# Chunk resets of the state scan moved from the PSUM decay tiles into delta, with the matching semaphore rework, two more hC products on the vector engine, and the x1T evacuation moved to the scalar engine

A Trainium2 kernel in raw Bass, reviewed for correctness before it was run.

## The reference

~~~python
import numpy as np
import jax
import jax.numpy as jnp
def _softmax(x, axis=-1):
    return jax.nn.softmax(x, axis=axis)
def _gelu(x):
    return jax.nn.gelu(x, approximate=True)
def _silu(x):
    return jax.nn.silu(x)
def _sigmoid(x):
    return jax.nn.sigmoid(x)
def _layernorm(x, axis=-1, eps=1e-05):
    m = jnp.mean(x, axis=axis, keepdims=True)
    v = jnp.var(x, axis=axis, keepdims=True)
    return (x - m) / jnp.sqrt(v + eps)
def _scatter_add(tgt, idx, src, axis=0):
    return tgt.at[idx].add(src)
def _segment_sum(src, seg, n):
    return jax.ops.segment_sum(src, seg, n)
kernel_name = 'mk_decoder_postln_d1_seqx_r4_25ef60'
def setup_inputs(seed: int=0):
    np.random.seed(seed)
    _w = jnp.asarray
    def _rec_inputs():
        import jax
        import jax.numpy as jnp
        _rk = jax.random.key(seed)
        x = -0.0002928 + 1 * jax.random.normal(jax.random.fold_in(_rk, 1), (32, 256, 256), jnp.float32)
        _lenS = 256 - jax.random.randint(jax.random.fold_in(_rk, 7), (32,), 0, max(1, 256 // 4) + 1, jnp.int32)
        _lenS2 = 256 - jax.random.randint(jax.random.fold_in(_rk, 8), (32,), 0, max(1, 256 // 4) + 1, jnp.int32)
        _ctx_1024P = jax.random.normal(jax.random.fold_in(_rk, 11), (32, 16, 256), jnp.float32)
        _ctx_1024c = jax.random.dirichlet(jax.random.fold_in(_rk, 511), 0.3 * jnp.ones((16,), jnp.float32), (32, 256))
        _ctx_1024t = jnp.einsum('bsk,bkd->bsd', _ctx_1024c, _ctx_1024P)
        _ctx_1024t = _ctx_1024t * jax.lax.rsqrt(jnp.mean(jnp.square(_ctx_1024t)) + 1e-12) * 0.953939
        ctx_1024 = -1.39393e-06 + 0.999914 * (_ctx_1024t + 0.3 * jax.random.normal(jax.random.fold_in(_rk, 611), (32, 256, 256), jnp.float32))
        return (x, ctx_1024)
    x, ctx_1024 = _rec_inputs()
    def _L0_attn_setup():
        import jax, jax.numpy as jnp
        import numpy as np
        CHUNK = 64
        key = jax.random.key(seed)
        ks = jax.random.split(key, 8)
        d_model, d_inner, n_state, dt_rank, k = (256, 512, 16, 64, 3)
        B, L = (2, 256)
        s = 0.02
        return {'x': jax.random.normal(ks[0], (B, L, d_model), jnp.float32), 'W_in': jax.random.normal(ks[1], (2 * d_inner, d_model), jnp.float32) * s, 'b_in': jnp.zeros((2 * d_inner,), jnp.float32), 'conv_w': jax.random.normal(ks[2], (d_inner, 1, k), jnp.float32) * s, 'conv_b': jnp.zeros((d_inner,), jnp.float32), 'W_x': jax.random.normal(ks[3], (dt_rank + 2 * n_state, d_inner), jnp.float32) * s, 'W_dt': jax.random.normal(ks[4], (d_inner, dt_rank), jnp.float32) * s, 'b_dt': jnp.zeros((d_inner,), jnp.float32), 'A_log': jax.random.normal(ks[5], (d_inner, n_state), jnp.float32), 'W_out': jax.random.normal(ks[6], (d_model, d_inner), jnp.float32) * s, 'b_out': jnp.zeros((d_model,), jnp.float32)}
    _L0_attn_all = _L0_attn_setup()
    _L0_attn_in = {k: v for k, v in _L0_attn_all.items() if k in ('W_in', 'b_in', 'conv_w', 'conv_b', 'W_x', 'W_dt', 'b_dt', 'A_log', 'W_out', 'b_out')}
    del _L0_attn_all
    def _L0_xattn_setup():
        import jax, jax.numpy as jnp
        import numpy as np
        D_MODEL = 256
        N_HEADS = 16
        D_K = D_MODEL // N_HEADS
        key = jax.random.key(seed)
        ks = jax.random.split(key, 11)
        B, S = (2, 512)
        scale = 1.0 / np.sqrt(D_MODEL)
        return {'query': jax.random.normal(ks[0], (B, S, D_MODEL), jnp.float32), 'key': jax.random.normal(ks[1], (B, S, D_MODEL), jnp.float32), 'value': jax.random.normal(ks[2], (B, S, D_MODEL), jnp.float32), 'w_q': jax.random.normal(ks[3], (D_MODEL, D_MODEL), jnp.float32) * scale, 'b_q': jnp.zeros((D_MODEL,), jnp.float32), 'w_k': jax.random.normal(ks[4], (D_MODEL, D_MODEL), jnp.float32) * scale, 'b_k': jnp.zeros((D_MODEL,), jnp.float32), 'w_v': jax.random.normal(ks[5], (D_MODEL, D_MODEL), jnp.float32) * scale, 'b_v': jnp.zeros((D_MODEL,), jnp.float32), 'w_o': jax.random.normal(ks[6], (D_MODEL, D_MODEL), jnp.float32) * scale, 'b_o': jnp.zeros((D_MODEL,), jnp.float32)}
    _L0_xattn_all = _L0_xattn_setup()
    _L0_xattn_in = {k: v for k, v in _L0_xattn_all.items() if k in ('w_q', 'b_q', 'w_k', 'b_k', 'w_v', 'b_v', 'w_o', 'b_o')}
    del _L0_xattn_all
    def _L0_ffn_setup():
        import jax, jax.numpy as jnp
        import numpy as np
        D_MODEL = 256
        D_FF = 704
        N_EXPERTS = 8
        key = jax.random.key(seed)
        k_in, k1, k2, k3 = jax.random.split(key, 4)
        scale = 0.02
        inputs = jax.random.normal(k_in, (4, N_EXPERTS * 512, D_MODEL), dtype=jnp.float32)
        w1 = jax.random.normal(k1, (N_EXPERTS, D_MODEL, D_FF), dtype=jnp.float32) * scale
        w3 = jax.random.normal(k3, (N_EXPERTS, D_MODEL, D_FF), dtype=jnp.float32) * scale
        w2 = jax.random.normal(k2, (N_EXPERTS, D_FF, D_MODEL), dtype=jnp.float32) * scale
        return {'inputs': inputs, 'w1': w1, 'w3': w3, 'w2': w2}
    _L0_ffn_all = _L0_ffn_setup()
    _L0_ffn_in = {k: v for k, v in _L0_ffn_all.items() if k in ('w1', 'w3', 'w2')}
    del _L0_ffn_all
    return {'x': x, 'ctx_1024': ctx_1024, 'L0_attn_W_in': _L0_attn_in['W_in'], 'L0_attn_b_in': _L0_attn_in['b_in'], 'L0_attn_conv_w': _L0_attn_in['conv_w'], 'L0_attn_conv_b': _L0_attn_in['conv_b'], 'L0_attn_W_x': _L0_attn_in['W_x'], 'L0_attn_W_dt': _L0_attn_in['W_dt'], 'L0_attn_b_dt': _L0_attn_in['b_dt'], 'L0_attn_A_log': _L0_attn_in['A_log'], 'L0_attn_W_out': _L0_attn_in['W_out'], 'L0_attn_b_out': _L0_attn_in['b_out'], 'L0_xattn_w_q': _L0_xattn_in['w_q'], 'L0_xattn_b_q': _L0_xattn_in['b_q'], 'L0_xattn_w_k': _L0_xattn_in['w_k'], 'L0_xattn_b_k': _L0_xattn_in['b_k'], 'L0_xattn_w_v': _L0_xattn_in['w_v'], 'L0_xattn_b_v': _L0_xattn_in['b_v'], 'L0_xattn_w_o': _L0_xattn_in['w_o'], 'L0_xattn_b_o': _L0_xattn_in['b_o'], 'L0_ffn_w1': _L0_ffn_in['w1'], 'L0_ffn_w3': _L0_ffn_in['w3'], 'L0_ffn_w2': _L0_ffn_in['w2']}
def reference(x, ctx_1024, L0_attn_W_in, L0_attn_b_in, L0_attn_conv_w, L0_attn_conv_b, L0_attn_W_x, L0_attn_W_dt, L0_attn_b_dt, L0_attn_A_log, L0_attn_W_out, L0_attn_b_out, L0_xattn_w_q, L0_xattn_b_q, L0_xattn_w_k, L0_xattn_b_k, L0_xattn_w_v, L0_xattn_b_v, L0_xattn_w_o, L0_xattn_b_o, L0_ffn_w1, L0_ffn_w3, L0_ffn_w2):
    import jax
    import jax.numpy as jnp
    def _L0_attn_ref(x, W_in, b_in, conv_w, conv_b, W_x, W_dt, b_dt, A_log, W_out, b_out):
        import jax, jax.numpy as jnp
        import numpy as np
        CHUNK = 64
        Bsz, L, _ = x.shape
        d_inner, n_state = A_log.shape
        dt_rank = W_dt.shape[1]
        k = conv_w.shape[-1]
        xr = x @ W_in.T + b_in
        xc, res = jnp.split(xr, 2, axis=-1)
        h = jnp.transpose(xc, (0, 2, 1))
        h = jax.lax.conv_general_dilated(h, conv_w, window_strides=(1,), padding=[(k - 1, 0)], dimension_numbers=('NCH', 'OIH', 'NCH'), feature_group_count=d_inner)
        h = h + conv_b[None, :, None]
        u = jax.nn.silu(jnp.transpose(h, (0, 2, 1)))
        xp = u @ W_x.T
        dlt, Bm, Cm = jnp.split(xp, [dt_rank, dt_rank + n_state], axis=-1)
        delta = jax.nn.softplus(dlt @ W_dt.T + b_dt)
        A = -jnp.exp(A_log)
        dA = jnp.exp(jnp.einsum('bld,dn->bldn', delta, A))
        dBu = jnp.einsum('bld,bln,bld->bldn', delta, Bm, u)
        nc = L // CHUNK
        dA_c = dA.reshape(Bsz, nc, CHUNK, d_inner, n_state).transpose(2, 0, 1, 3, 4)
        dBu_c = dBu.reshape(Bsz, nc, CHUNK, d_inner, n_state).transpose(2, 0, 1, 3, 4)
        C_c = Cm.reshape(Bsz, nc, CHUNK, n_state).transpose(2, 0, 1, 3)
        def step(carry, inp):
            a, bu, c = inp
            carry = a * carry + bu
            y = jnp.einsum('bkdn,bkn->bkd', carry, c)
            return (carry, y)
        init = jnp.zeros((Bsz, nc, d_inner, n_state), x.dtype)
        _, ys = jax.lax.scan(step, init, (dA_c, dBu_c, C_c))
        y = ys.transpose(1, 2, 0, 3).reshape(Bsz, L, d_inner)
        y = y * jax.nn.silu(res)
        return y @ W_out.T + b_out
    def _L0_xattn_ref(query, key, value, w_q, b_q, w_k, b_k, w_v, b_v, w_o, b_o):
        import jax, jax.numpy as jnp
        import numpy as np
        D_MODEL = 256
        N_HEADS = 16
        D_K = D_MODEL // N_HEADS
        B, S, _ = query.shape
        def proj(x, w, b):
            y = jnp.einsum('bsd,ed->bse', x, w) + b
            return y.reshape(B, -1, N_HEADS, D_K).transpose(0, 2, 1, 3)
        q = proj(query, w_q, b_q)
        k = proj(key, w_k, b_k)
        v = proj(value, w_v, b_v)
        scores = jnp.einsum('bhqd,bhkd->bhqk', q, k) / np.sqrt(D_K)
        attn = jax.nn.softmax(scores, axis=-1)
        out = jnp.einsum('bhqk,bhkd->bhqd', attn, v)
        out = out.transpose(0, 2, 1, 3).reshape(B, S, D_MODEL)
        out = jnp.einsum('bsd,ed->bse', out, w_o) + b_o
        return out
    def _L0_ffn_ref(inputs, w1, w3, w2):
        import jax, jax.numpy as jnp
        import numpy as np
        D_MODEL = 256
        D_FF = 704
        N_EXPERTS = 8
        B, T, D = inputs.shape
        E = w1.shape[0]
        C = T // E
        x = inputs.reshape(B, E, C, D)
        gate = jnp.einsum('becd,edf->becf', x, w1)
        up = jnp.einsum('becd,edf->becf', x, w3)
        h = jax.nn.silu(gate) * up
        out = jnp.einsum('becf,efd->becd', h, w2)
        return out.reshape(B, T, D)
    x = _layernorm(x + _L0_attn_ref(x, L0_attn_W_in, L0_attn_b_in, L0_attn_conv_w, L0_attn_conv_b, L0_attn_W_x, L0_attn_W_dt, L0_attn_b_dt, L0_attn_A_log, L0_attn_W_out, L0_attn_b_out), axis=-1)
    x = _layernorm(x + _L0_xattn_ref(x, ctx_1024, ctx_1024, L0_xattn_w_q, L0_xattn_b_q, L0_xattn_w_k, L0_xattn_b_k, L0_xattn_w_v, L0_xattn_b_v, L0_xattn_w_o, L0_xattn_b_o), axis=-1)
    x = _layernorm(x + _L0_ffn_ref(x, L0_ffn_w1, L0_ffn_w3, L0_ffn_w2), axis=-1)
    return x
_drawn_inputs = setup_inputs
def setup_inputs(seed=0):
    import zlib
    import numpy as np
    out = dict(_drawn_inputs(seed))
    spreads = {'L0_attn_b_in': (0.0, 0.8),
     'L0_attn_conv_b': (0.0, 0.8),
     'L0_attn_b_dt': (0.0, 0.8),
     'L0_attn_b_out': (0.0, 0.1),
     'L0_xattn_b_q': (0.0, 0.405),
     'L0_xattn_b_k': (0.0, 0.8),
     'L0_xattn_b_v': (0.0, 0.1),
     'L0_xattn_b_o': (0.0, 0.1)}
    factors = {'L0_attn_W_in': 8.0,
     'L0_attn_conv_w': 8.0,
     'L0_attn_W_x': 8.0,
     'L0_attn_W_dt': 8.0,
     'L0_attn_A_log': 8.0,
     'L0_attn_W_out': 8.0}
    for name, (base, spread) in spreads.items():
        noise = np.random.default_rng([zlib.crc32(name.encode()), seed]).standard_normal(out[name].shape)
        drawn = base * np.exp(spread * noise) if base else spread * noise
        out[name] = jnp.asarray(drawn.astype(out[name].dtype))
    for name, factor in factors.items():
        out[name] = (out[name] * factor).astype(out[name].dtype)
    return out
~~~

## The kernel before

This version passed the check below.

Parts that the change does not touch are left out, as marked.

~~~python
import math
from contextlib import ExitStack
import numpy as np
import concourse.bass as bass
from concourse import mybir
F32 = mybir.dt.float32
F32R = mybir.dt.float32r
ALU = mybir.AluOpType
ACT = mybir.ActivationFunctionType
AX = mybir.AxisListType
P = 128
B, L, D = 32, 256, 256
DI, NS, RANK, TAPS = 512, 16, 64, 3
CH = 64
NCH = L // CH
ND = DI // P
KD = D // P
TT = L // P
H, DK = 16, 16
HG = 4
NG = H // HG
SK = 96
E, FF = 8, 704
FT = (FF + P - 1) // P
FL = FF - (FT - 1) * P
FU = FF + 2 * FL
EC = L // E
ET = B * EC
EJ = ET // P
ND_PS = 4
EPS = 1e-5
CT = 32
NU = DI // CT
QS = 4
NDA = 3
NB = 3
NH = 7
RP = 4
HC_DVE = [(1, 0), (1, 1), (4, 1), (5, 0), (5, 1), (6, 1), (8, 0), (9, 1), (10, 0), (10, 1), (14, 1)]
HC_POOL = [t for t in range(NU) if (t, 0) not in HC_DVE or (t, 1) not in HC_DVE]
NPROB = 5
NX = 4
BC = 2 * P
ARENA = (NH + NB + 4 + RP) * QS * L
EXP_LN = "natural_log_exp_and_others"
SLOTS = 16
O_CONV = 1
O_GATE = 2
O_SILU = 9
O_XP = 9
O_DT = 10
O_SP = 10
O_REP = 13
O_SCAN = 17
O_OUT = 36
O_N1 = 40
O_K = 31
O_X1T = 40
O_Q = 43
O_V = 44
O_LD = 48
O_S = 48
O_MT = 52
O_E = 57
O_PV = 61
O_ON = 63
O_ONT = 78
O_OF = 80
O_N2 = 82
O_X2T = 94
LATE_S = (B - 2) * H + 2
LATE_ST = (B - 2) * H - 6
# ... lines 73 to 106 left out
class Shared:
    def __init__(self, nc, ctx, io, x2_dram, x2T_dram):
        self.io, self.x2_dram, self.x2T_dram = io, x2_dram, x2T_dram
        self.ident = ctx.enter_context(nc.sbuf_tensor("ident", [P, P], F32))
        self.arena = ctx.enter_context(nc.sbuf_tensor("arena", [P, ARENA], F32))
# ... lines 112 to 115 left out
        self.x, self.xT, self.w13_in, self.w2_in = ([ctx.enter_context(nc.semaphore(f"{n}_loaded_{i}")) for i in range(2)]
                                           for n in ("x2", "x2T", "w13", "w2"))
        self.x2_st = [ctx.enter_context(nc.semaphore(f"x2_stored_{i}")) for i in range(2)]
        self.x2T_st = ctx.enter_context(nc.semaphore("x2T_stored"))
        self.last = ctx.enter_context(nc.semaphore("last_columns_ready"))
# ... lines 121 to 144 left out
def mixers(nc, io, x2_dram, scratch, shared):
    q_dram, k_dram, m_dram, d_dram, w_dram, bc_dram = scratch
    with ExitStack() as ctx:
        def sb(name, shape, dt=F32):
            return ctx.enter_context(nc.sbuf_tensor(name, shape, dt))
        def sem(name):
            return ctx.enter_context(nc.semaphore(name))
# ... lines 152 to 188 left out
        m_rows = sb("m_rows", [HG * TT, 2, 2, P], F32R)
        probs = sb("probs", [P, NPROB, TT, L])
        oT = sb("oT", [P, 2, L])
        rsum = sb("rsum", [P, TT, HG])
        on = sb("on", [P, TT, D])
        onT = x1T
        x2T = sb("x2T_batch", [P, KD, L])
        def bank(name, shape):
            return ctx.enter_context(nc.psum_tensor(name, shape, F32))
        dA = [bank(f"dA_ps{i}", [P, 2, NCH, CH]) for i in range(NDA)]
        y_ps = bank("y_ps", [P, L + P])
        a_ps = bank("a_ps", [P, 2, L])
        f_ps = bank("f_ps", [P, 2, L])
        s_ps = bank("s_ps", [P, TT, L])
        st_ps = bank("st_ps", [P, TT, L])
        def scores_bank(n):
            spare = dA[0][:].rearrange("p q c t -> p q (c t)")
            return spare if n >= LATE_S and n % 2 else s_ps[:]
        def scores_T_bank(n):
            spare = dA[1][:].rearrange("p q c t -> p q (c t)")
            return spare if n >= LATE_ST and n % 2 else st_ps[:]
        s_conv_ld, s_bias_ld = sem("conv_weights_loaded"), sem("bias_loaded")
        s_const = sem("weights_loaded")
        s_front = sem("front_weights_loaded")
        s_const_p = sem("const_set_pool")
        s_const_v = sem("const_set_dve")
        s_const_a = sem("const_set_act")
        s_xT, s_ctxT, s_xtok = sem("xT_loaded"), sem("ctxT_loaded"), sem("x_tok_loaded")
        s_conv_mm, s_conv = sem("conv_done"), sem("conv_evacuated")
        s_gate_mm, s_gate = sem("gate_done"), sem("gate_evacuated")
        s_gsilu, s_u = sem("gate_silu_done"), sem("u_ready")
        s_xp_mm, s_xp = sem("x_proj_done"), sem("x_proj_evacuated")
        s_bc_st = sem("bc_in_dram")
        s_bc = [sem(f"bc_replicated_{i}") for i in range(2)]
        s_dt_mm, s_delta, s_w = sem("dt_proj_done"), sem("delta_ready"), sem("w_ready")
        s_d_st, s_w_st = sem("delta_in_dram"), sem("w_in_dram")
        s_rep = [sem(f"delta_w_replicated_{i}") for i in range(NU // 4)]
        s_dA, s_dBu = sem("dA_ready"), sem("dBu_ready")
        s_scan, s_scan_v = [sem(f"half_{i}_scanned") for i in range(2)], sem("scan_done_in_psum")
        s_hC, s_hC_v = sem("hC_done_pool"), sem("hC_done_dve")
        s_sum = sem("states_summed")
        s_g = sem("gated")
        s_out_mm = sem("out_proj_done")
        s_r1, s_st1, s_mv1, s_ln1 = sem("residual1"), sem("stats1"), sem("moments1"), sem("ln1_steps")
        s_x1 = sem("x1_ready")
        s_x1T_mm, s_x1T = sem("x1T_transposed"), sem("x1T_ready")
        s_q_mm, s_q_hi, s_q_lo = sem("q_done"), sem("q_high"), sem("q_low")
        s_k_mm, s_k_hi, s_k_lo = sem("k_done"), sem("k_high"), sem("k_low")
# ... lines 237 to 252 left out
        odd = h[:, 3, 0, 0:1]
        rows, row_scales = (h[:, i].rearrange("p q t -> p (q t)")[:, 0:BC + 2 * L] for i in (1, 2))
        bias_parts = [(odd, "odd"), (rows, "rows"), (row_scales, "row_scales"), (a_neg[:], "a_log")]
        front_weights = [(w_x[:], "w_x"), (w_dt[:], "w_dt"), (w_gate[:], "w_gate")]
        weights = [
            (sel[:], "sel"), (w_out[:], "w_out"),
            (w_k[:], "w_k"), (ident[:], "ident"), (w_q[:], "w_q"), (w_v[:], "w_v"), (w_o[:], "w_o"),
        ]
        N_WEIGHTS = len(weights)
        N_ROWS = 3 + NDA
        N_CONV = 5 + NDA + TAPS * KD
        N_SET = N_CONV + 2
        STACK_DMAS = 9
        X2_DMAS = P // EC
        block = ctx.enter_context(nc.Block())
        @block.sync
        def _(sp):
            for tile, name in bias_parts:
                sp.dma_start(tile, io[name]).then_inc(s_bias_ld, 16)
            sp.dma_start(w_xc.rearrange("p q t -> p (q t)"), io["w_xc"]).then_inc(s_conv_ld, 16)
            sp.dma_start(conv_rows, io["conv_rows"].partition_broadcast(P)).then_inc(s_conv_ld, 16)
            def load_weights():
                for tile, name in front_weights:
                    sp.dma_start(tile, io[name]).then_inc(s_front, 16)
                sp.wait_ge(s_const_v, N_SET)
                for tile, name in weights:
                    sp.dma_start(tile, io[name]).then_inc(s_const, 16)
                sp.wait_ge(s_const_p, 4)
            def load_x(b):
                src = of_batch(io["xT"], b)
                wait_all(sp, (s_conv_mm, ND, b.back(1), ND), (s_gate_mm, ND, b.back(1), ND))
                sp.dma_start(xT[:, :, TAPS - 1:], src).then_inc(s_xT, 16)
                if not b.back(1):
                    load_weights()
            def bc_load(b):
                wait_all(sp, (s_bc_st, 16, b, 16), (s_hC, len(HC_POOL), b.back(2), len(HC_POOL)),
                         (s_hC_v, len(HC_DVE), b.back(2), len(HC_DVE)))
                rows = bc_dram[b.par].rearrange("(j a q) t -> j (a q t)", j=4, a=2)
                for j in range(4):
                    dst = bc_r[CT * j:CT * (j + 1), b.par].rearrange("p a q t -> p (a q t)")
                    sp.dma_start(dst, rows[j].partition_broadcast(CT)).then_inc(s_bc[b.par], 16)
            def delta_store(b):
                wait_all(sp, (s_delta, 2, b, 2), *[(s, 128, b.back(2), 128) for s in s_rep])
                sp.dma_start(d_dram[b.par], delta[:].rearrange("p k t -> p (k t)")).then_inc(s_d_st, 16)
            def w_store(b):
                wait_all(sp, (s_w, 1, b, 1), *[(s, 128, b.back(2), 128) for s in s_rep])
                sp.dma_start(w_dram[b.par], u[:].rearrange("p k t -> p (k t)")).then_inc(s_w_st, 16)
            def replicate(part):
                def piece(b):
                    n = b.value(NU // RP, part)
                    cols = slice(RP * L * part, RP * L * (part + 1))
                    wait_all(sp, (s_d_st, 16, b, 16), (s_w_st, 16, b, 16))
                    if n >= 2:
                        sp.wait_ge(s_dA, 2 * RP * (n - 1))
                        sp.wait_ge(s_dBu, RP * (n - 1))
                    for tile, dram in ((delta_r, d_dram), (w_r, w_dram)):
                        src = dram[b.par].rearrange("(i s) c -> i (s c)", s=4)[:, cols]
                        for j in range(4):
                            dst = tile[CT * j:CT * (j + 1), n % 2].rearrange("p g t -> p (g t)")
                            sp.dma_start(dst, src).then_inc(s_rep[part], 16)
                return piece
            def load_x_tok(b):
# ... lines 315 to 386 left out
            sp.wait_ge(s_m_dram, 16 * B * NG)
            sp.wait_ge(s_d_st, 16 * B)
            sp.wait_ge(s_w_st, 16 * B)
            sp.wait_ge(s_bc_st, 16 * B)
        @block.gpsimd
        def _(pool):
            nc.gpsimd.memset(k_st[4 * DK:SK].bitcast(F32), 0.0).then_inc(s_const_p, 1)
            pool.wait_ge(s_const_p, 1)
            nc.gpsimd.memset(q_st[4 * DK:SK].bitcast(F32), 0.0).then_inc(s_const_p, 1)
            pool.wait_ge(s_const_p, 2)
            nc.gpsimd.memset(v[:], 1.0).then_inc(s_const_p, 1)
            pool.wait_ge(s_const_p, 3)
            nc.gpsimd.memset(k_st[4 * DK:4 * DK + 2].bitcast(F32), 1.0).then_inc(s_const_p, 1)
            pool.wait_ge(s_const_v, N_SET)
            def w_piece(b):
                pool.wait_ge(s_delta, b.value(2, 2))
                pool.wait_ge(s_xp_mm, b.value(1, 1))
                pool.tensor_tensor(u[:], u[:], delta[:], ALU.mult).then_inc(s_w, 1)
            def dBu_piece(t):
                def piece(b):
                    n = b.value(NU, t)
                    pool.wait_ge(s_rep[t // 4], b.value(128, 128))
                    pool.wait_ge(s_bc[b.par], b.same_parity(64))
                    if n >= NB:
                        pool.wait_ge(s_scan[1], n - NB + 1)
                    pool.tensor_tensor(dBu[:, n % NB], w_r[:, n // RP % 2, t % RP].unsqueeze(1).to_broadcast([P, QS, L]),
                                       bc_r[:, b.par, 0], ALU.mult).then_inc(s_dBu, 1)
                return piece
            def hC_piece(t):
                def piece(b):
                    n = b.value(NU, t)
                    halves = [half for half in range(2) if (t, half) not in HC_DVE]
                    states = slice(2 * halves[0], 2 * halves[-1] + 2)
                    pool.wait_ge(s_scan[halves[-1]], n + 1)
                    pool.tensor_tensor(h[:, n % NH, states], h[:, n % NH, states], bc_r[:, b.par, 1, states],
                                       ALU.mult).then_inc(s_hC, 1)
                return piece
            run_steps([
# ... lines 425 to 429 left out
        def _(act):
            nc.scalar.preload_act_table_set(EXP_LN)
            act.wait_ge(s_bias_ld, 16 * len(bias_parts))
            act.wait_ge(s_const_v, N_ROWS)
            nc.scalar.activation(bias[:], rows, ACT.Copy).then_inc(s_const_a, 1)
            nc.scalar.activation(a_neg[:], a_neg[:], ACT.Exp).then_inc(s_const_a, 1)
            def conv_evac(half):
                def piece(b):
                    act.wait_ge(s_conv_mm, b.value(ND, 2 * half + 2))
                    if b.back(1):
                        act.wait_ge(s_w_st, b.back(1).value(16, 16))
                    nc.scalar.activation(u[:, 2 * half:2 * half + 2], a_ps[:], ACT.Copy).then_inc(s_conv, 1)
                return piece
            def gate_evac(half):
                def piece(b):
                    act.wait_ge(s_gate_mm, b.value(ND, 2 * half + 2))
                    if b.back(2):
                        act.wait_ge(s_g, b.back(2).value(ND, 2 * half + 2))
                    nc.scalar.activation(gate[:, b.par, 2 * half:2 * half + 2], f_ps[:], ACT.Copy).then_inc(s_gate, 1)
                return piece
            def silu_gate(b):
# ... lines 451 to 469 left out
            def xp_evac(b):
                act.wait_ge(s_xp_mm, b.value(1, 1))
                if b.back(1):
                    act.wait_ge(s_dt_mm, b.back(1).value(ND, ND))
                    act.wait_ge(s_bc_st, b.back(1).value(16, 16))
                nc.scalar.activation(xp[0:RANK + 2 * NS], a_ps[0:RANK + 2 * NS, 0, :], ACT.Copy).then_inc(s_xp, 1)
            def softplus(b):
                if not b.back(1):
                    act.wait_ge(s_const_v, N_SET)
                    act.wait_ge(s_const_p, 4)
                if b.back(1):
                    act.wait_ge(s_w, b.back(1).value(1, 1))
                    act.wait_ge(s_d_st, b.back(1).value(16, 16))
                for half, ps in enumerate((a_ps, f_ps)):
                    act.wait_ge(s_dt_mm, b.value(ND, 2 * half + 2))
                    nc.scalar.activation(delta[:, 2 * half:2 * half + 2], ps[:], ACT.Softplus).then_inc(s_delta, 1)
                nc.scalar.preload_act_table_set(EXP_LN)
            def decay(t, half):
                def piece(b):
                    n = b.value(2 * NU, 2 * t + half)
                    act.wait_ge(s_rep[t // 4], b.value(128, 128))
                    if n >= NDA:
                        act.wait_ge(s_scan[(n - NDA) % 2], (n - NDA) // 2 + 1)
                    for q in range(2):
                        last = nc.scalar.activation(
                            dA[n % NDA][:, q, :, 1:],
                            delta_r[:, n // (2 * RP) % 2, t % RP].rearrange("p (c t) -> p c t", t=CH)[:, :, 1:],
                            ACT.Exp, scale=a_neg[:, t, 2 * half + q:2 * half + q + 1])
                    last.then_inc(s_dA, 1)
                return piece
            def norm(i, s_mv, s_steps, s_x):
                def piece(b):
                    act.wait_ge(s_mv, b.value(TT, TT))
                    nc.scalar.activation(rstd[:, i], mv[:, i, :, 1], ACT.Ln, bias=eps).then_inc(s_steps, 1)
                    act.wait_ge(s_steps, b.value(5, 1))
                    nc.scalar.activation(rstd[:, i], rstd[:, i], ACT.Exp, scale=-0.5).then_inc(s_steps, 1)
                    act.wait_ge(s_steps, b.value(5, 2))
                    nc.scalar.activation(nrstd[:, i], rstd[:, i], ACT.Copy, scale=-1.0).then_inc(s_steps, 1)
                    act.wait_ge(s_steps, b.value(5, 3))
                    for tt in range(TT):
                        nc.scalar.activation(shift[:, i, tt:tt + 1], mv[:, i, tt, 0:1], ACT.Identity,
                                             scale=nrstd[:, i, tt:tt + 1]).then_inc(s_steps, 1)
                    for tt in range(TT):
                        act.wait_ge(s_steps, b.value(5, 4 + tt))
                        nc.scalar.activation(xt[:, b.c % NX, tt], xt[:, b.c % NX, tt], ACT.Identity, bias=shift[:, i, tt:tt + 1],
                                             scale=rstd[:, i, tt:tt + 1]).then_inc(s_x, 1)
                return piece
            def v_evac(b):
# ... lines 518 to 520 left out
                nc.scalar.activation(v[:, b.par, :, :, 0:DK], f_ps[:].rearrange("p a (h i) -> p a h i", i=DK),
                                     ACT.Copy).then_inc(s_v, 1)
            def high(s_mm, s_hi, s_dram, steps_back):
                def piece(b):
                    act.wait_ge(s_mm, b.value(KD, KD))
                    if b.back(steps_back):
                        act.wait_ge(s_dram, b.back(steps_back).value(16, 16))
                    nc.scalar.activation(parts[:, 0], a_ps[:], ACT.Copy).then_inc(s_hi, 1)
                return piece
            def bc_store(b):
                wait_all(act, (s_xp, 1, b, 1), (s_bc[b.par], 32, b.back(2), 64 - 32 * b.par))
                act.dma_start(bc_dram[b.par], xp[RANK:RANK + 2 * NS]).then_inc(s_bc_st, 16)
            def store_x2(b):
                rows = x2_dram.rearrange("(a e n r) d -> n e r a d", a=TT, e=P // EC, r=EC)
                rows = rows[bass.ds(b.c, 1)].rearrange("n e r a d -> (n e) r a d")
                wait_all(act, (s_x2, TT, b, TT))
                for q in range(X2_DMAS):
                    act.dma_start(rows[q], xt[EC * q:EC * (q + 1), b.c % NX]).then_inc(s_x2_st[b.par], 16)
            def softmax_exp(hd):
                def piece(b):
# ... lines 541 to 544 left out
                    nc.scalar.activation(probs[:, n % NPROB], scores_T_bank(n), ACT.Exp,
                                         scale=float(DK) ** -0.5).then_inc(s_exp, 1)
                return piece
            def oT_evac(gr):
                def piece(b):
                    act.wait_ge(s_pv, b.value(NG, gr + 1))
                    before = b if gr >= 2 else b.back(1)
                    if before:
                        act.wait_ge(s_on_mm, before.value(NG, gr - 1 if gr >= 2 else NG + gr - 1))
                    nc.scalar.activation(oT[:, gr % 2], f_ps[:, 0], ACT.Copy).then_inc(s_oT, 1)
                return piece
            def onT_evac(b):
                act.wait_ge(s_onT_mm, b.value(1, 1))
                act.wait_ge(s_q_mm, b.ahead(2).value(KD, KD))
                nc.scalar.activation(onT[:], a_ps[:], ACT.Copy).then_inc(s_onT, 1)
            def x2T_evac(b):
                act.wait_ge(s_x2T_mm, b.value(1, 1))
                if b.back(1):
                    act.wait_ge(s_x2T_st, b.back(1).value(16, 16))
                if b.c == B - 1:
                    for e in range(2):
                        nc.scalar.activation(shared.x2T[:, e, :, ET - EC:], a_ps[:, :, EC * e:EC * (e + 1)],
                                             ACT.Copy).then_inc(shared.last, 1)
                nc.scalar.activation(x2T[:], a_ps[:], ACT.Copy).then_inc(s_x2T, 1)
            def max_high(gr):
                def piece(b):
# ... lines 571 to 576 left out
                    nc.scalar.activation(m_rows[:, gr % 2, 0], y_ps[0:HG * TT, L:], ACT.Copy,
                                         scale=-1.0).then_inc(s_m_hi, 1)
                return piece
            def max_store(gr):
# ... lines 581 to 594 left out
            run_steps([
# ... lines 596 to 606 left out
                *[(O_MT + HG * gr + 1, max_high(gr)) for gr in range(NG)],
                (O_N2, norm(1, s_mv2, s_ln2, s_x2)),
                *[(O_CONV + 4 * half + 3, conv_evac(half)) for half in range(2)],
                (O_ONT - 1, onT_evac),
                *[(O_PV + HG * gr + 1, oT_evac(gr)) for gr in range(NG)],
                (O_XP + 1, bc_store),
                (O_Q + 1, high(s_q_mm, s_q_hi, s_k_dram, 0)),
                *[(O_SCAN + t - 1, decay(t, 1)) for t in range(NU)],
                *[(O_E + hd, softmax_exp(hd)) for hd in range(H)],
                (O_X2T, x2T_evac),
                (O_N1 - 3, norm(0, s_mv1, s_ln1, s_x1)),
            ], B)
        @block.vector
        def _(dve):
            nc.vector.memset(xT[:, :, 0:TAPS - 1], 0.0).then_inc(s_const_v, 1)
            nc.vector.memset(eps, EPS).then_inc(s_const_v, 1)
            for i in range(NDA):
                nc.vector.memset(dA[i][:], 0.0).then_inc(s_const_v, 1)
            dve.wait_ge(s_bias_ld, 16 * len(bias_parts))
            nc.vector.tensor_tensor(rows, rows, row_scales, ALU.mult).then_inc(s_const_v, 1)
            dve.wait_ge(s_conv_ld, 32)
            for tap in range(TAPS):
                for k in range(KD):
                    nc.vector.tensor_tensor(w_conv[:, tap, k], w_xc[:, 2 * k:2 * k + 2].rearrange("p q t -> p (q t)"),
                                            conv_rows[:, tap * DI:(tap + 1) * DI], ALU.mult).then_inc(s_const_v, 1)
            dve.wait_ge(s_const_a, 1)
            for first, last, cols in ((0, 96, BC), (96, P, 2 * BC)):
                nc.vector.scalar_tensor_tensor(out=bias[first:last, 0:cols], in0=bias[first:last, 0:cols].bitcast(F32),
                                               scalar=odd[first:last], in1=rows[first:last, 0:cols],
                                               op0=ALU.mult, op1=ALU.add).then_inc(s_const_v, 1)
            nc.vector.memset(xp[RANK + 2 * NS:RANK + 2 * NS + 1], 1.0).then_inc(s_const_v, 1)
            dve.wait_ge(s_const_a, 2)
            nc.vector.tensor_scalar(a_neg[:], a_neg[:], -1.0, None, ALU.mult).then_inc(s_const_v, 1)
            dve.wait_ge(s_const_v, N_SET)
            dve.wait_ge(s_const_p, 4)
            dve.wait_ge(s_const, 16 * N_WEIGHTS)
            def scan(t, half):
                def piece(b):
                    n = b.value(NU, t)
                    dve.wait_ge(s_dA, 2 * n + half + 1)
                    dve.wait_ge(s_dBu, n + 1)
                    decays = dA[(2 * n + half) % NDA][:].rearrange("p q c t -> p (q c t)")
                    dst = h[:, n % NH, 2 * half:2 * half + 2].rearrange("p q t -> p (q t)")
                    if (t, half) not in HC_DVE:
                        if n >= NH:
                            dve.wait_ge(s_sum, (n - NH) // 4 + 1)
                    else:
                        dst = decays
                    nc.vector.tensor_tensor_scan(
                        dst, decays, dBu[:, n % NB, 2 * half:2 * half + 2].rearrange("p q t -> p (q t)"),
                        0.0, ALU.mult, ALU.add).then_inc(s_scan_v if (t, half) in HC_DVE else s_scan[half], 1)
                return piece
            def hC_piece(t, half):
                def piece(b):
                    n = b.value(NU, t)
                    state = dA[(2 * n + half) % NDA]
                    dve.wait_ge(s_scan_v, b.value(len(HC_DVE), HC_DVE.index((t, half)) + 1))
                    if n >= NH:
                        dve.wait_ge(s_sum, (n - NH) // 4 + 1)
                    nc.vector.tensor_tensor(
                        h[:, n % NH, 2 * half:2 * half + 2], state[:].rearrange("p q c t -> p q (c t)"),
                        bc_r[:, b.par, 1, 2 * half:2 * half + 2], ALU.mult).then_inc(s_hC_v, 1)
                return piece
            def clear_starts(t, half):
                def piece(b):
                    state = dA[(2 * b.value(NU, t) + half) % NDA]
                    dve.wait_ge(s_hC_v, b.value(len(HC_DVE), HC_DVE.index((t, half)) + 1))
                    nc.vector.memset(state[:, :, :, 0:1], 0.0).then_inc(s_scan[half], 1)
                return piece
            def gating(m):
                def piece(b):
                    dve.wait_ge(s_sum, b.value(ND, m + 1))
                    dve.wait_ge(s_gsilu, b.value(1, 1))
                    if b.back(1):
                        dve.wait_ge(s_out_mm, b.back(1).value(TT, TT))
                    nc.vector.tensor_tensor(g[:, m], y_ps[:, 0:L], gate[:, b.par, m], ALU.mult).then_inc(s_g, 1)
                return piece
            def residual(i, s_mm, src_ps, s_r, s_st, s_mv, s_steps, s_in, per_batch):
                def piece(b):
                    r = xt[:, b.c % NX]
                    dve.wait_ge(s_mm, b.value(TT, TT))
                    dve.wait_ge(s_in, b.value(per_batch, per_batch))
                    nc.vector.tensor_tensor(r, src_ps[:], r, ALU.add).then_inc(s_r, 1)
                    dve.wait_ge(s_r, b.value(1, 1))
                    for tt in range(TT):
# ... lines 692 to 719 left out
            def head_norm(gr):
                def piece(b):
# ... lines 722 to 728 left out
                    nc.vector.reciprocal(rsum[:], src[:, :, :, DK]).then_inc(s_rsum, 1)
                    dve.wait_ge(s_rsum, b.value(NG, gr + 1))
                    if b.back(1):
                        dve.wait_ge(s_onT_mm, b.back(1).value(1, 1))
                    dst = on[:, :, HG * DK * gr:HG * DK * (gr + 1)].rearrange("p a (h i) -> p a h i", i=DK)
                    nc.vector.tensor_tensor(dst, src[:, :, :, 0:DK],
                                            rsum[:].unsqueeze(3).to_broadcast([P, TT, HG, DK]),
                                            ALU.mult).then_inc(s_on, 1)
                return piece
            def x1T_evac(b):
                dve.wait_ge(s_x1T_mm, b.value(1, 1))
                if b.back(3):
                    dve.wait_ge(s_of_mm, b.back(3).value(TT, TT))
                nc.vector.tensor_copy(x1T[:], a_ps[:]).then_inc(s_x1T, 1)
            run_steps([
                *[(O_SCAN + t, scan(t, 0)) for t in range(NU)],
                (O_OF + 1, residual(1, s_of_mm, a_ps, s_r2, s_st2, s_mv2, s_ln2, s_x1, TT)),
                (O_X1T + 1, x1T_evac),
                (O_K + 1, low(s_k_hi, s_k_lo)),
                (O_OUT + 1, residual(0, s_out_mm, a_ps, s_r1, s_st1, s_mv1, s_ln1, s_xtok, 16)),
                *[(O_ON + HG * gr + 1, head_norm(gr)) for gr in range(NG)],
                *[(O_SCAN + t, scan(t, 1)) for t in range(NU)],
                *[(O_SCAN + t, hC_piece(t, half)) for t, half in HC_DVE],
                *[(O_S + hd + 1, row_max(hd)) for hd in range(H)],
                *[(O_SCAN + 4 * m + 6, gating(m)) for m in range(ND)],
                *[(O_SCAN + t, clear_starts(t, half)) for t, half in HC_DVE],
                (O_Q + 1, low(s_q_hi, s_q_lo)),
                *[(O_MT + HG * gr + 1, max_low(gr)) for gr in range(NG)],
            ], B)
        @block.tensor
        def _(pe):
            pe.wait_ge(s_const_v, N_CONV)
            bank_a, bank_f, bank_y = Bank(), Bank(), Bank()
            def mm(out, lhsT, rhs, first, last):
                return nc.tensor.matmul(out, lhsT, rhs, start=first, stop=last)
# ... lines 764 to 797 left out
            def x_proj(b):
                if not b.back(1):
                    pe.wait_ge(s_front, 16 * len(front_weights))
                    pe.wait_ge(s_const_v, N_SET)
                pe.wait_ge(s_u, b.value(1, 1))
                bank_a.wait_read(pe)
# ... lines 804 to 807 left out
            def dt_proj(m):
                def piece(b):
                    bank, ps = ((bank_a, a_ps), (bank_f, f_ps))[m // 2]
                    pe.wait_ge(s_xp, b.value(1, 1))
                    if m % 2 == 0:
                        bank.wait_read(pe)
                    mm(ps[:, m % 2], w_dt[:, m * P:(m + 1) * P], xp[:], True, True).then_inc(s_dt_mm, 1)
                    bank.read_by(s_delta, 2, b, m // 2 + 1)
                return piece
            def state_sum(m):
                def piece(b):
                    n = b.value(NU, 4 * m)
                    if m == 0 and not b.back(1):
                        pe.wait_ge(s_const, 16 * N_WEIGHTS)
                        pe.wait_ge(s_const_p, 4)
                    pe.wait_ge(s_hC, b.value(len(HC_POOL), sum(t < 4 * m + 4 for t in HC_POOL)))
                    pe.wait_ge(s_hC_v, b.value(len(HC_DVE), sum(t < 4 * m + 4 for t, _ in HC_DVE)))
                    bank_y.wait_read(pe)
                    for q in range(QS):
# ... lines 827 to 869 left out
            def x_of(b):
                return xt[:, b.c % NX]
            def transpose(source, s_src, per, s_mm, s_read, bank, dst):
                def piece(b):
                    src = source(b)
                    pe.wait_ge(s_src, b.value(per, per))
                    bank.wait_read(pe)
                    for k in range(KD):
                        for tt in range(TT):
# ... lines 879 to 883 left out
            def q_proj(m):
                def piece(b):
                    pe.wait_ge(s_x1T, b.value(1, 1))
                    if m == 0:
                        bank_a.wait_read(pe)
# ... lines 889 to 893 left out
                    bank_a.read_by(s_q_lo, 1, b, 1)
                return piece
            def scores(hd):
                def piece(b):
                    pe.wait_ge(s_stack[hd // HG], b.value(STACK_DMAS * 16, STACK_DMAS * 16))
                    n = b.value(H, hd)
                    if n:
                        pe.wait_ge(s_max, n - 1 if n > LATE_S + 1 else n)
                    if n == LATE_S + 1:
                        for half in range(2):
                            pe.wait_ge(s_scan[half], NU * B)
                    out = scores_bank(n)
                    for tt in range(TT):
                        i = mm(out[:, tt], q_st[:, hd, tt * P:(tt + 1) * P], k_st[:, hd], True, True)
                    i.then_inc(s_s_mm, 1)
                return piece
            def max_transpose(gr):
                def piece(b):
                    pe.wait_ge(s_max, b.value(H, HG * gr + HG))
# ... lines 913 to 916 left out
                    bank_y.read_by(s_m_lo, NG, b, gr + 1)
                return piece
            def scores_T(hd):
                def piece(b):
                    pe.wait_ge(s_m_row, b.value(NG * 16, 16 * (hd // HG) + 16))
                    n = b.value(H, hd)
                    if n:
                        pe.wait_ge(s_exp, n - 1 if n > LATE_ST + 1 else n)
                    if n == LATE_ST + 1:
                        for half in range(2):
                            pe.wait_ge(s_scan[half], NU * B)
                    out = scores_T_bank(n)
                    for kt in range(TT):
                        i = mm(out[:, kt], k_st[:, hd, kt * P:(kt + 1) * P], q_st[:, hd], True, True)
                    i.then_inc(s_st_mm, 1)
                return piece
            def pv(gr):
                def piece(b):
                    pe.wait_ge(s_exp, b.value(H, HG * gr + HG))
# ... lines 936 to 955 left out
            def attn_out(tt):
                def piece(b):
# ... lines 958 to 962 left out
                    for k in range(KD):
                        i = mm(a_ps[:, tt, :], onT[:, k, tt * P:(tt + 1) * P], w_o[:, k], False,
                               tt == TT - 1 and k == KD - 1)
                    i.then_inc(s_of_mm, 1)
                    bank_a.read_by(s_r2, 1, b, 1)
                return piece
# ... lines 969 to 989 left out
def experts(nc, out, shared):
    with ExitStack() as ctx:
        def sb(name, shape, dt=F32):
            return ctx.enter_context(nc.sbuf_tensor(name, shape, dt))
        def sem(name):
            return ctx.enter_context(nc.semaphore(name))
        HALF = ET // 2
# ... lines 997 to 1003 left out
        def bank(name):
            return ctx.enter_context(nc.psum_tensor(name, [P, HALF], F32))
# ... lines 1006 to 1014 left out
        OUTS = P // EC
# ... lines 1016 to 1048 left out
        def _(act):
# ... lines 1050 to 1061 left out
            def norm(b):
# ... lines 1063 to 1065 left out
                nc.scalar.preload_act_table_set(EXP_LN)
                nc.scalar.activation(rstd[:], tmp[:, 4], ACT.Ln, bias=eps[:, 0:1], scale=1.0 / D).then_inc(f_act, 1)
                act.wait_ge(f_act, b.value(2, 1))
                nc.scalar.activation(rstd[:], rstd[:], ACT.Exp, scale=-0.5).then_inc(f_act, 1)
            run_steps([(2 * SLOTS, norm), (SLOTS + 1, gates)], E)
        @block.vector
        def _(dve):
            nc.vector.memset(eps[:], EPS).then_inc(f_const_v, 1)
            def product(i):
                def piece(b):
# ... lines 1076 to 1083 left out
                    nc.vector.tensor_tensor(hT[first:last, i // 2, HALF * (i % 2):HALF * (i % 2 + 1)],
                                            silu[first:last, i % 2], ups[first:last], ALU.mult).then_inc(f_h, 1)
                return piece
            def shifts(b):
# ... lines 1088 to 1176 left out
def decoder_layer(nc, io, out):
    x2_dram = nc.dram_tensor("x2_rows", (E * ET, D), F32, kind="Internal").ap()
    x2T_dram = nc.dram_tensor("x2_columns", (KD, E, P, ET), F32, kind="Internal").ap()
    q_dram = nc.dram_tensor("q_parts_dram", (2, 2, D, L), F32, kind="Internal").ap()
    k_dram = nc.dram_tensor("k_parts_dram", (2, 2, D, L), F32, kind="Internal").ap()
    m_dram = nc.dram_tensor("max_rows_dram", (NG, 2, HG * L), F32, kind="Internal").ap()
    d_dram = nc.dram_tensor("delta_dram", (2, P, ND * L), F32, kind="Internal").ap()
    w_dram = nc.dram_tensor("w_dram", (2, P, ND * L), F32, kind="Internal").ap()
    bc_dram = nc.dram_tensor("bc_dram", (2, 2 * NS, L), F32, kind="Internal").ap()
# ... lines 1186 to 1189 left out
def layouts(inputs):
# ... lines 1191 to 1220 left out
    return {
# ... lines 1222 to 1237 left out
        "sel": np.tile(np.eye(CT, dtype=np.float32), (P // CT, 1)),
    }
def kernel(**inputs):
# ... lines 1241 to 1244 left out
    io = {k.removeprefix("in_"): nc.dram_tensor(k, a.shape, mybir.dt.from_np(a.dtype), kind="ExternalInput").ap()
          for k, a in arrays.items()}
    out = nc.dram_tensor("out", (B, L, D), F32, kind="ExternalOutput").ap()
# ... lines 1248 to 1251 left out
~~~

## The change

The scan must restart every 64 steps. Instead of keeping zeroed start columns in the PSUM decay tiles, the kernel overwrites delta at each chunk start with 1e30 after `w = u * delta` is formed, so that `exp(A * delta)` gives a decay of zero there. This removes the setup memsets and the per-tile `clear_starts` from the vector engine, and each decay becomes one contiguous row per state. The vector time saved takes on two more hC products, and the x1T evacuation moves to the scalar engine.

~~~diff
--- before.py
+++ after.py
@@ -28,16 +28,17 @@
 ET = B * EC
 EJ = ET // P
 ND_PS = 4
 EPS = 1e-5
+CUT = 1e30
 CT = 32
 NU = DI // CT
 QS = 4
 NDA = 3
 NB = 3
 NH = 7
 RP = 4
-HC_DVE = [(1, 0), (1, 1), (4, 1), (5, 0), (5, 1), (6, 1), (8, 0), (9, 1), (10, 0), (10, 1), (14, 1)]
+HC_DVE = [(1, 0), (1, 1), (3, 1), (4, 1), (5, 0), (5, 1), (6, 1), (8, 0), (9, 1), (10, 0), (10, 1), (12, 1), (14, 1)]
 HC_POOL = [t for t in range(NU) if (t, 0) not in HC_DVE or (t, 1) not in HC_DVE]
 NPROB = 5
 NX = 4
 BC = 2 * P
@@ -194,19 +195,19 @@
         onT = x1T
         x2T = sb("x2T_batch", [P, KD, L])
         def bank(name, shape):
             return ctx.enter_context(nc.psum_tensor(name, shape, F32))
-        dA = [bank(f"dA_ps{i}", [P, 2, NCH, CH]) for i in range(NDA)]
+        dA = [bank(f"dA_ps{i}", [P, 2, L]) for i in range(NDA)]
         y_ps = bank("y_ps", [P, L + P])
         a_ps = bank("a_ps", [P, 2, L])
         f_ps = bank("f_ps", [P, 2, L])
         s_ps = bank("s_ps", [P, TT, L])
         st_ps = bank("st_ps", [P, TT, L])
         def scores_bank(n):
-            spare = dA[0][:].rearrange("p q c t -> p q (c t)")
+            spare = dA[0][:]
             return spare if n >= LATE_S and n % 2 else s_ps[:]
         def scores_T_bank(n):
-            spare = dA[1][:].rearrange("p q c t -> p q (c t)")
+            spare = dA[1][:]
             return spare if n >= LATE_ST and n % 2 else st_ps[:]
         s_conv_ld, s_bias_ld = sem("conv_weights_loaded"), sem("bias_loaded")
         s_const = sem("weights_loaded")
         s_front = sem("front_weights_loaded")
@@ -220,12 +221,12 @@
         s_xp_mm, s_xp = sem("x_proj_done"), sem("x_proj_evacuated")
         s_bc_st = sem("bc_in_dram")
         s_bc = [sem(f"bc_replicated_{i}") for i in range(2)]
         s_dt_mm, s_delta, s_w = sem("dt_proj_done"), sem("delta_ready"), sem("w_ready")
-        s_d_st, s_w_st = sem("delta_in_dram"), sem("w_in_dram")
+        s_cut, s_d_st, s_w_st = sem("delta_cut_at_chunks"), sem("delta_in_dram"), sem("w_in_dram")
         s_rep = [sem(f"delta_w_replicated_{i}") for i in range(NU // 4)]
         s_dA, s_dBu = sem("dA_ready"), sem("dBu_ready")
-        s_scan, s_scan_v = [sem(f"half_{i}_scanned") for i in range(2)], sem("scan_done_in_psum")
+        s_scan = [sem(f"half_{i}_scanned") for i in range(2)]
         s_hC, s_hC_v = sem("hC_done_pool"), sem("hC_done_dve")
         s_sum = sem("states_summed")
         s_g = sem("gated")
         s_out_mm = sem("out_proj_done")
@@ -258,10 +259,10 @@
             (sel[:], "sel"), (w_out[:], "w_out"),
             (w_k[:], "w_k"), (ident[:], "ident"), (w_q[:], "w_q"), (w_v[:], "w_v"), (w_o[:], "w_o"),
         ]
         N_WEIGHTS = len(weights)
-        N_ROWS = 3 + NDA
-        N_CONV = 5 + NDA + TAPS * KD
+        N_ROWS = 3
+        N_CONV = 5 + TAPS * KD
         N_SET = N_CONV + 2
         STACK_DMAS = 9
         X2_DMAS = P // EC
         block = ctx.enter_context(nc.Block())
@@ -291,9 +292,9 @@
                 for j in range(4):
                     dst = bc_r[CT * j:CT * (j + 1), b.par].rearrange("p a q t -> p (a q t)")
                     sp.dma_start(dst, rows[j].partition_broadcast(CT)).then_inc(s_bc[b.par], 16)
             def delta_store(b):
-                wait_all(sp, (s_delta, 2, b, 2), *[(s, 128, b.back(2), 128) for s in s_rep])
+                wait_all(sp, (s_cut, 1, b, 1), *[(s, 128, b.back(2), 128) for s in s_rep])
                 sp.dma_start(d_dram[b.par], delta[:].rearrange("p k t -> p (k t)")).then_inc(s_d_st, 16)
             def w_store(b):
                 wait_all(sp, (s_w, 1, b, 1), *[(s, 128, b.back(2), 128) for s in s_rep])
                 sp.dma_start(w_dram[b.par], u[:].rearrange("p k t -> p (k t)")).then_inc(s_w_st, 16)
@@ -401,8 +402,11 @@
             def w_piece(b):
                 pool.wait_ge(s_delta, b.value(2, 2))
                 pool.wait_ge(s_xp_mm, b.value(1, 1))
                 pool.tensor_tensor(u[:], u[:], delta[:], ALU.mult).then_inc(s_w, 1)
+                pool.wait_ge(s_w, b.value(1, 1))
+                starts = delta[:].rearrange("p k (c t) -> p k c t", t=CH)[:, :, :, 0:1]
+                nc.gpsimd.memset(starts, CUT).then_inc(s_cut, 1)
             def dBu_piece(t):
                 def piece(b):
                     n = b.value(NU, t)
                     pool.wait_ge(s_rep[t // 4], b.value(128, 128))
@@ -488,14 +492,17 @@
                 def piece(b):
                     n = b.value(2 * NU, 2 * t + half)
                     act.wait_ge(s_rep[t // 4], b.value(128, 128))
                     if n >= NDA:
-                        act.wait_ge(s_scan[(n - NDA) % 2], (n - NDA) // 2 + 1)
+                        b_was, rest = divmod(n - NDA, 2 * NU)
+                        was = divmod(rest, 2)
+                        if was in HC_DVE:
+                            act.wait_ge(s_hC_v, len(HC_DVE) * b_was + HC_DVE.index(was) + 1)
+                        else:
+                            act.wait_ge(s_scan[was[1]], NU * b_was + was[0] + 1)
                     for q in range(2):
                         last = nc.scalar.activation(
-                            dA[n % NDA][:, q, :, 1:],
-                            delta_r[:, n // (2 * RP) % 2, t % RP].rearrange("p (c t) -> p c t", t=CH)[:, :, 1:],
-                            ACT.Exp, scale=a_neg[:, t, 2 * half + q:2 * half + q + 1])
+                            dA[n % NDA][:, q], delta_r[:, n // (2 * RP) % 2, t % RP], ACT.Exp, scale=a_neg[:, t, 2 * half + q:2 * half + q + 1])
                     last.then_inc(s_dA, 1)
                 return piece
             def norm(i, s_mv, s_steps, s_x):
                 def piece(b):
@@ -526,8 +533,13 @@
                     if b.back(steps_back):
                         act.wait_ge(s_dram, b.back(steps_back).value(16, 16))
                     nc.scalar.activation(parts[:, 0], a_ps[:], ACT.Copy).then_inc(s_hi, 1)
                 return piece
+            def x1T_evac(b):
+                act.wait_ge(s_x1T_mm, b.value(1, 1))
+                if b.back(3):
+                    act.wait_ge(s_of_mm, b.back(3).value(TT, TT))
+                nc.scalar.activation(x1T[:], a_ps[:], ACT.Copy).then_inc(s_x1T, 1)
             def bc_store(b):
                 wait_all(act, (s_xp, 1, b, 1), (s_bc[b.par], 32, b.back(2), 64 - 32 * b.par))
                 act.dma_start(bc_dram[b.par], xp[RANK:RANK + 2 * NS]).then_inc(s_bc_st, 16)
             def store_x2(b):
@@ -612,17 +624,16 @@
                 (O_XP + 1, bc_store),
                 (O_Q + 1, high(s_q_mm, s_q_hi, s_k_dram, 0)),
                 *[(O_SCAN + t - 1, decay(t, 1)) for t in range(NU)],
                 *[(O_E + hd, softmax_exp(hd)) for hd in range(H)],
+                (O_X1T, x1T_evac),
                 (O_X2T, x2T_evac),
                 (O_N1 - 3, norm(0, s_mv1, s_ln1, s_x1)),
             ], B)
         @block.vector
         def _(dve):
             nc.vector.memset(xT[:, :, 0:TAPS - 1], 0.0).then_inc(s_const_v, 1)
             nc.vector.memset(eps, EPS).then_inc(s_const_v, 1)
-            for i in range(NDA):
-                nc.vector.memset(dA[i][:], 0.0).then_inc(s_const_v, 1)
             dve.wait_ge(s_bias_ld, 16 * len(bias_parts))
             nc.vector.tensor_tensor(rows, rows, row_scales, ALU.mult).then_inc(s_const_v, 1)
             dve.wait_ge(s_conv_ld, 32)
             for tap in range(TAPS):
@@ -644,35 +655,29 @@
                 def piece(b):
                     n = b.value(NU, t)
                     dve.wait_ge(s_dA, 2 * n + half + 1)
                     dve.wait_ge(s_dBu, n + 1)
-                    decays = dA[(2 * n + half) % NDA][:].rearrange("p q c t -> p (q c t)")
+                    decays = dA[(2 * n + half) % NDA][:].rearrange("p q t -> p (q t)")
                     dst = h[:, n % NH, 2 * half:2 * half + 2].rearrange("p q t -> p (q t)")
                     if (t, half) not in HC_DVE:
                         if n >= NH:
                             dve.wait_ge(s_sum, (n - NH) // 4 + 1)
                     else:
                         dst = decays
                     nc.vector.tensor_tensor_scan(
                         dst, decays, dBu[:, n % NB, 2 * half:2 * half + 2].rearrange("p q t -> p (q t)"),
-                        0.0, ALU.mult, ALU.add).then_inc(s_scan_v if (t, half) in HC_DVE else s_scan[half], 1)
+                        0.0, ALU.mult, ALU.add).then_inc(s_scan[half], 1)
                 return piece
             def hC_piece(t, half):
                 def piece(b):
                     n = b.value(NU, t)
                     state = dA[(2 * n + half) % NDA]
-                    dve.wait_ge(s_scan_v, b.value(len(HC_DVE), HC_DVE.index((t, half)) + 1))
+                    dve.wait_ge(s_scan[half], n + 1)
                     if n >= NH:
                         dve.wait_ge(s_sum, (n - NH) // 4 + 1)
                     nc.vector.tensor_tensor(
-                        h[:, n % NH, 2 * half:2 * half + 2], state[:].rearrange("p q c t -> p q (c t)"),
+                        h[:, n % NH, 2 * half:2 * half + 2], state[:],
                         bc_r[:, b.par, 1, 2 * half:2 * half + 2], ALU.mult).then_inc(s_hC_v, 1)
-                return piece
-            def clear_starts(t, half):
-                def piece(b):
-                    state = dA[(2 * b.value(NU, t) + half) % NDA]
-                    dve.wait_ge(s_hC_v, b.value(len(HC_DVE), HC_DVE.index((t, half)) + 1))
-                    nc.vector.memset(state[:, :, :, 0:1], 0.0).then_inc(s_scan[half], 1)
                 return piece
             def gating(m):
                 def piece(b):
                     dve.wait_ge(s_sum, b.value(ND, m + 1))
@@ -734,25 +739,18 @@
                     nc.vector.tensor_tensor(dst, src[:, :, :, 0:DK],
                                             rsum[:].unsqueeze(3).to_broadcast([P, TT, HG, DK]),
                                             ALU.mult).then_inc(s_on, 1)
                 return piece
-            def x1T_evac(b):
-                dve.wait_ge(s_x1T_mm, b.value(1, 1))
-                if b.back(3):
-                    dve.wait_ge(s_of_mm, b.back(3).value(TT, TT))
-                nc.vector.tensor_copy(x1T[:], a_ps[:]).then_inc(s_x1T, 1)
             run_steps([
                 *[(O_SCAN + t, scan(t, 0)) for t in range(NU)],
                 (O_OF + 1, residual(1, s_of_mm, a_ps, s_r2, s_st2, s_mv2, s_ln2, s_x1, TT)),
-                (O_X1T + 1, x1T_evac),
                 (O_K + 1, low(s_k_hi, s_k_lo)),
                 (O_OUT + 1, residual(0, s_out_mm, a_ps, s_r1, s_st1, s_mv1, s_ln1, s_xtok, 16)),
                 *[(O_ON + HG * gr + 1, head_norm(gr)) for gr in range(NG)],
                 *[(O_SCAN + t, scan(t, 1)) for t in range(NU)],
                 *[(O_SCAN + t, hC_piece(t, half)) for t, half in HC_DVE],
                 *[(O_S + hd + 1, row_max(hd)) for hd in range(H)],
                 *[(O_SCAN + 4 * m + 6, gating(m)) for m in range(ND)],
-                *[(O_SCAN + t, clear_starts(t, half)) for t, half in HC_DVE],
                 (O_Q + 1, low(s_q_hi, s_q_lo)),
                 *[(O_MT + HG * gr + 1, max_low(gr)) for gr in range(NG)],
             ], B)
         @block.tensor
@@ -899,8 +897,9 @@
                     n = b.value(H, hd)
                     if n:
                         pe.wait_ge(s_max, n - 1 if n > LATE_S + 1 else n)
                     if n == LATE_S + 1:
+                        pe.wait_ge(s_hC_v, len(HC_DVE) * B)
                         for half in range(2):
                             pe.wait_ge(s_scan[half], NU * B)
                     out = scores_bank(n)
                     for tt in range(TT):
@@ -922,8 +921,9 @@
                     n = b.value(H, hd)
                     if n:
                         pe.wait_ge(s_exp, n - 1 if n > LATE_ST + 1 else n)
                     if n == LATE_ST + 1:
+                        pe.wait_ge(s_hC_v, len(HC_DVE) * B)
                         for half in range(2):
                             pe.wait_ge(s_scan[half], NU * B)
                     out = scores_T_bank(n)
                     for kt in range(TT):
~~~

## The check

The check is the build for the chip, then a run in the instruction-level simulator with its race detector on. The run must end, and the outputs must be finite and agree with the reference within bounds. The ways it can end:

A. it passes
B. a data race: two accesses to the same memory (SBUF, PSUM or DRAM) that nothing orders, a PSUM bank conflict among them
C. a semaphore race: a wait that different increments can meet, or an increment or clear that is not ordered with a wait and can change what the wait sees
D. deadlock or hang: instructions wait on each other for ever, whether the build finds the cycle, the simulator stops, or the run times out
E. NaN or inf turns up in an output or on the way
F. wrong values: finite, but they differ from the reference by more than the check allows
G. a read of memory that was never written or still holds another tile's data, or an access out of bounds
H. the build refuses the kernel: no space, an operand or instruction that the hardware rules do not allow, or a check of the builder such as low-precision accumulation
I. the chip stops the program with an error

## The review, before the run

**Numerics of the cut (riskiest idea).** `a_neg` is `-exp(A_log)`, with `A_log` equal to 8 times a normal draw.
- Over 8192 draws the low end is about -32, so |A| is at least about 1e-14. Then A·1e30 is about -1e16 and Exp gives 0.
- At the high end A reaches about 1e14. For |A| above 3.4e8 the product overflows to -inf inside the activation. The Trainium skill's page "ScalarE: Activation LUTs" gives exp(-Inf) = 0 after the affine. No inf is stored, since delta holds a finite 1e30.
- The scan then computes 0·state + dBu with a finite state, as before.

**Who reads the cut delta.** `w_piece` uses the true delta first and waits `s_w` before the memset. `delta_r` feeds only `decay`; `dBu` uses `w_r`. The strided view hits t = 0, 64, 128, 192 of all four k blocks.

**Order on delta.**
- Softplus reaches Pool through `s_delta`, Pool reaches `delta_store` through `s_cut`, and the store reaches the next softplus through `s_d_st`.
- `s_cut` rises once per batch, matching `(s_cut, 1, b, 1)`.
- SP now waits for Pool at `delta_store`. `w_store` already waited for the same Pool piece. Before `w_piece(b)`, Pool needs batch b-1's replications, which by the O_* offsets are issued earlier.

**Setup counts.**
- xT memset, eps and rows make 3 = `N_ROWS`.
- Six conv products and two bias operations make 11 = `5 + TAPS * KD`.
- xp and a_neg make 13 = `N_SET`.
- The dA tiles need no memset, because Exp now writes all 256 columns of both q rows before any scan reads them.

**dA bank reuse.**
- `decay` n needs the last access to n-3 to be finished. For a Pool half that is the scan: `NU * b_was + t + 1` equals the old formula.
- For a vector half it is the hC read: `len(HC_DVE) * b_was + index + 1`. hC pieces are issued in list order at `O_SCAN + t`, t = 0..15. That spans exactly one 16-slot batch, so batches cannot interleave and the index is the true count.
- For halves that were already in `HC_DVE` the wait ends no later than before, since `clear_starts` came after hC in the same vector slot.

**s_scan.** Each half gets exactly one increment per t, all from the vector queue in order. Pool's dBu reuse waits `s_scan[1]` after both halves, as it already did for halves not in `HC_DVE`. The vector hC waits `s_scan[half] >= n + 1` for its own scan.

**Late score banks.** dA[0] and dA[1] are taken over at n = 483 and n = 475. Both places now wait `len(HC_DVE) * B` = 416 on `s_hC_v` plus 512 on each `s_scan`, so the hC reads are covered.

**Two new HC_DVE entries.** t = 3 and t = 12 keep half 0 on Pool, so `HC_POOL` stays at 13 entries. Pool touches states 0:2 and the vector engine states 2:4. `state_sum` and `bc_load` derive their counts from the lists. hC still waits `s_sum` before writing h.

**x1T on the scalar engine.**
- The source and the `s_x1T_mm` and `s_of_mm` waits are unchanged, and only the scalar engine now increments `s_x1T`. `onT_evac` already writes this tile with the same Copy, so the dtype is fine.
- The tile's overwrite stays ordered by `s_of_mm` of batch b-3 and by PE order after the earlier `q_proj`.
- The new risk is a stall cycle. Offset 40 is slot 8 modulo 16, and the piece stands after `conv_evac(1)`, `decay` and `softmax_exp` in that slot. The PE transpose needs `conv_evac(1)` and the earlier `norm(0)`, both ahead of it. `x_proj`, which needs slot-9 scalar work, comes later.
- This rests on the PE transpose sitting at `O_X1T`, in lines left out. The old vector evacuation at `O_X1T + 1` supports that.

**Least trusted place:** the new position of `x1T_evac` on the scalar queue, then the overflow to -inf in `decay`.

A 82%, B 3%, C 1%, D 6%, E 2%, F 3%, G 1%, H 1%, I 1%.

Forecast: A

## The result

The version produced NaN or inf.

~~~text
NonfiniteError: dt.float32@arena_set+14336:[[18432, 128], [1, 256]]_scaled_and_biased has 4 nonfinite elements, 0.01220703125%
~~~

## The repair

A later version passed the same check. Against the failing version:

~~~diff
--- before.py
+++ after.py
@@ -23,19 +23,19 @@
 E, FF = 8, 704
 FT = (FF + P - 1) // P
 FL = FF - (FT - 1) * P
 FU = FF + 2 * FL
 EC = L // E
 ET = B * EC
 EJ = ET // P
 ND_PS = 4
 EPS = 1e-5
-CUT = 1e30
+CUT = 1e20
 CT = 32
 NU = DI // CT
 QS = 4
 NDA = 3
 NB = 3
 NH = 7
 RP = 4
 HC_DVE = [(1, 0), (1, 1), (3, 1), (4, 1), (5, 0), (5, 1), (6, 1), (8, 0), (9, 1), (10, 0), (10, 1), (12, 1), (14, 1)]
 HC_POOL = [t for t in range(NU) if (t, 0) not in HC_DVE or (t, 1) not in HC_DVE]
~~~

## Why

**The fault.** Two lines together make it. `CUT = 1e30` is written into delta at each chunk start by `nc.gpsimd.memset(starts, CUT).then_inc(s_cut, 1)`. Then `decay` runs `ACT.Exp` over the replicated row with `scale=a_neg[:, t, 2 * half + q:2 * half + q + 1]`.

The activation multiplies its input by the scale before the function is applied. At a chunk start that product is A · 1e30, and fp32 ends at about 3.40e38. Any |A| above 3.4e8 therefore gives -inf.

Such values are ordinary here. `a_neg` is -exp(A_log), and the inputs multiply `L0_attn_A_log` by 8.0, so A_log is 8 times a normal draw. The limit ln(3.4e8) is about 19.6, or 2.46 standard deviations. Roughly 0.7% of the 512 × 16 = 8192 values lie above it, some 57 of them, and one column of 128 partitions holds about one on average.

**How the message fits.**
- The row pitch 18432 is `ARENA` = (7 + 3 + 4 + 4) · 4 · 256.
- Offset 14336 is 14 · 1024, the start of the last 4 · 1024 columns. That room equals `delta_r` plus `w_r` at 2 · 4 · 256 each. The carving of the arena is in lines left out, so reading this as `delta_r` is an inference.
- The width of 256 is one state row of `decay`.
- Four elements out of 128 · 256 is 0.01220703125%. A row has four chunk starts (0, 64, 128, 192), so the count fits one partition whose A is too large.
- The suffix `_scaled_and_biased` names the value after scale and bias, before the exponential.

The version before could not fail this way. It left column 0 of each chunk out of the activation and kept zeros in the PSUM tiles, so the scale only ever met true delta values.

**The repair.** One line changes: `CUT = 1e20`. Overflow now needs |A| above 3.4e18, so A_log above about 42.7, or 5.3 standard deviations. The decay still has to be zero: exp falls below the smallest fp32 subnormal at about -104, so |A| must exceed about 1e-18, or A_log above about -41.4, 5.2 standard deviations on the other side. Extremes of 8192 draws are near 4, where the products run from about 1e6 to about 1e34. All are finite, and all give zero.

This removes the infinity itself and does not merely hide it from the check. It stays a bound on the data, though: much wider A_log values would break either end. At 1e30 the window was lopsided, with ample room at the small end and too little at the large.

Everything else in the change is identical in the passing version. The semaphore rework, the two extra `HC_DVE` entries, the scalar-engine `x1T_evac` and the dropped memsets have nothing to do with the failure.

If `delta_r` starts at that offset, the row is its slot (0, 0), which `decay` reads for `t` = 0 or 8. The evidence does not settle which state or partition was hit. Whether the failing version's outputs would have been right with the non-finite check off is not run.

## On a chip

Probably only the checker objects. The Trainium skill's page "ScalarE: Activation LUTs" says that exp gives 0 for -Inf after the affine step (measured), which is the decay the kernel wants, so the stored value would be the same finite zero. No chip run of this kernel is shown.

## The review in hindsight

The review found the cause and dismissed it. It wrote: "For |A| above 3.4e8 the product overflows to -inf inside the activation" and then "No inf is stored, since delta holds a finite 1e30." It gave E 2% and forecast A.

The unchecked assumption was that only stored values matter. The check's case covers a non-finite value "on the way", and the scaled input of an activation is such a value. The page's rule that exp(-Inf) is 0 settles the result on the chip, not whether the simulator tolerates the operand.

The review also did not count how often its own threshold is crossed. Its own estimate of the high end, about 1e14, times `CUT = 1e30` is 1e44, far past fp32. With A_log = 8 times a normal draw, 19.6 is only 2.46 standard deviations, so dozens of the 8192 values are expected to overflow and a failure at the first such row was certain once the operand was checked.

It ranked this second among the least trusted places, behind the scalar queue position of `x1T_evac`, which the passing version keeps unchanged.

## What to carry to other kernels

When a sentinel is pushed through a scaled activation to force a limit, compute sentinel × scale over the whole range of the scale. It must be large enough to saturate at the smallest scale and stay below 3.4e38 at the largest. Derive that range from the input generator, factors included, and place the sentinel in the middle of the window. A special-value rule that makes the final result correct does not make an infinite intermediate acceptable to a simulator that checks the scaled input.
